# A change to a kernel

A Trainium2 kernel in Tile for eight cores. Each change is traced through the code before it is run; then its result is given, and at the end why.

## The inputs

From the reference program:

~~~python
kernel_name = 'mk_xattn_ffn_d2_seqx_r8_c8e7ea'
~~~

The reference program's inputs, by name, type and shape, before any split over the cores:

~~~text
x: bfloat16 [8, 128, 256]
ctx_2048: bfloat16 [8, 128, 256]
L0_xattn_ssm_kernel: bfloat16 [16, 256]
L0_xattn_D: bfloat16 [16]
L0_ffn_Wr: bfloat16 [256, 8]
L0_ffn_Wg: bfloat16 [8, 256, 256]
L0_ffn_Wu: bfloat16 [8, 256, 256]
L0_ffn_Wd: bfloat16 [8, 256, 256]
L1_xattn_theta_w: bfloat16 [64, 128]
L1_xattn_theta_b: bfloat16 [64]
L1_xattn_phi_w: bfloat16 [64, 128]
L1_xattn_phi_b: bfloat16 [64]
L1_xattn_g_w: bfloat16 [64, 128]
L1_xattn_g_b: bfloat16 [64]
L1_xattn_ln_gamma: bfloat16 [64, 256]
L1_xattn_ln_beta: bfloat16 [64, 256]
L1_xattn_out_w: bfloat16 [128, 64]
L1_xattn_out_b: bfloat16 [128]
L1_ffn_gate_w: bfloat16 [32, 256]
L1_ffn_w11: bfloat16 [32, 128, 256]
L1_ffn_w33: bfloat16 [32, 128, 256]
L1_ffn_w22: bfloat16 [32, 256, 128]
L1_ffn_sw1: bfloat16 [256, 256]
L1_ffn_sw2: bfloat16 [256, 256]
L1_ffn_sw3: bfloat16 [256, 256]
~~~

## The kernel

This version passes the check below.

~~~python
from concourse import mybir
import concourse.bass as bass
from concourse.kernels.custom_comms import mesh
A = mybir.ActivationFunctionType
O = mybir.AluOpType
X = mybir.AxisListType.X
BF = mybir.dt.bfloat16
HF = mybir.dt.float16
F32 = mybir.dt.float32
G = [list(range(8))]
S8 = ("core_a", "core_b", "hbm")
def input_shard_spec():
    r = {n: (S8, None, None) for n in ("x", "ctx_2048", "L1_ffn_w11", "L1_ffn_w33", "L1_ffn_w22")}
    for n in ("L1_ffn_sw1", "L1_ffn_sw3", "L1_ffn_sw2"):
        r[n] = (S8, None)
    return r
def kernel(tc, ins, outs):
    nc = tc.nc
    E = mybir.EngineType
    with tc.tile_pool(name="sb", bufs=1) as sb, tc.tile_pool(name="wk", bufs=2) as wk, tc.tile_pool(
        name="ps", bufs=2, space=bass.MemoryType.PSUM
    ) as ps, tc.tile_pool(name="acc", bufs=1, space=bass.MemoryType.PSUM) as accp, tc.tile_pool(
        name="dr", bufs=1, space=bass.MemoryType.DRAM
    ) as dr:
        wallA = sb.tile([128, 8, 4, 4, 128], BF, name="wallA")
        wallB = sb.tile([128, 8, 4, 256], BF, name="wallB")
        wallS = sb.tile([128, 8, 2, 96], BF, name="wallS")
        every = sb.tile([128, 8, 256], BF, name="every")
        with tc.collective(
            replica_groups=G, shared_outs=[wallA[:], wallB[:], wallS[:], every[:]], sems=5
        ) as co, tc.manual_schedule(engines={E.PE, E.Activation, E.Pool, E.DVE, E.SP}):
            body(tc, ins, outs, sb, wk, ps, accp, dr, wallA, wallB, wallS, every, co)
def body(tc, ins, outs, sb, wk, ps, accp, dr, wallA, wallB, wallS, every, co):
    nc = tc.nc
    V, S, P, T = nc.vector, nc.scalar, nc.gpsimd, nc.tensor
    ld = nc.sync.dma_start
    cnt = [0]
    def mtile(shape, dt, tag="m"):
        cnt[0] += 1
        return ps.tile(shape, dt, name=f"pm{cnt[0]}", tag=tag)
    def sbt(name, shape, dt):
        return sb.tile(shape, dt, name=name)
    ssm = ins["L0_xattn_ssm_kernel"]
    pad = dr.tile([16, 384], BF, name="pad")
    zr = sbt("zr", [16, 128], BF)
    V.memset(zr[:], 0.0)
    nc.scalar.dma_start(pad[:, 128:384], ssm[:, :])
    ctx = sbt("ctx", [128, 256], BF)
    ld(ctx[:], ins["ctx_2048"][0])
    ld(pad[:, 0:128], zr[:])
    x0 = sbt("x0", [128, 256], BF)
    ld(x0[:], ins["x"][0])
    raw = {}
    for n in ("w11", "w33", "w22"):
        raw[n] = sbt("raw" + n, [128, 4 * 256], BF)
    for n in ("w11", "w33"):
        ld(raw[n][:].rearrange("p (e d) -> p e d", e=4), ins["L1_ffn_" + n].rearrange("e i d -> i e d"))
    TT = sbt("TT", [128, 16, 256], BF)
    p_ap = pad[:, :]
    for k in range(4):
        src = bass.AP(p_ap.tensor, p_ap.offset + 1 + k * 4 * 384, [[1, 128], [384, 4], [1, 256]])
        ld(TT[:, k * 4 : k * 4 + 4, :], src)
    ld(
        raw["w22"][:].rearrange("p (e c i) -> p e c i", e=4, c=2),
        ins["L1_ffn_w22"].rearrange("e (c p) i -> p e c i", p=128),
    )
    shst = sbt("shst", [128, 256], BF)
    for k, n in enumerate(("sw1", "sw3", "sw2", "gate_w")):
        ld(shst[k * 32 : k * 32 + 32, :], ins["L1_ffn_" + n][:, :])
    thph = sbt("thph", [128, 128], BF)
    ld(thph[0:64, :], ins["L1_xattn_theta_w"][:, :])
    ld(thph[64:128, :], ins["L1_xattn_phi_w"][:, :])
    wr = sbt("wr", [128, 2, 8], BF)
    ld(wr[:], ins["L0_ffn_Wr"].rearrange("(c p) e -> p c e", p=128))
    Wg, Wu, Wd = (sbt(n, [128, 8, 2, 256], BF) for n in ("Wg", "Wu", "Wd"))
    for half in range(2):
        for t, n in ((Wg, "L0_ffn_Wg"), (Wu, "L0_ffn_Wu"), (Wd, "L0_ffn_Wd")):
            ld(t[:, half * 4 : half * 4 + 4], ins[n][half * 4 : half * 4 + 4].rearrange("e (c p) i -> p e c i", p=128))
    ident = sbt("ident", [128, 128], BF)
    P.memset(ident[:], 1.0)
    P.affine_select(ident[:], ident[:], pattern=[[-1, 128]], compare_op=O.is_equal, fill=0.0, base=0, channel_multiplier=1)
    Dc = sbt("Dc", [128, 1], BF)
    P.dma_start(Dc[:], ins["L0_xattn_D"][:].unsqueeze(1).to_broadcast([16, 8]))
    bd = sbt("bd", [128, 16, 8], BF)
    P.memset(bd[:], 1.0)
    P.affine_select(bd[:], bd[:], pattern=[[-8, 16], [0, 8]], compare_op=O.is_ge, fill=0.0, base=0, channel_multiplier=1)
    P.affine_select(bd[:], bd[:], pattern=[[8, 16], [0, 8]], compare_op=O.is_ge, fill=0.0, base=7, channel_multiplier=-1)
    mhalf = sbt("mhalf", [128, 1], F32)
    V.memset(mhalf[:], -0.5)
    ones64 = sbt("ones64", [64, 64], F32)
    V.memset(ones64[:], 1.0 / 64.0)
    dmy = sbt("dmy", [128, 4], F32)
    S.activation(dmy[:, 0:1], mhalf[:], A.Silu)
    identh = sbt("identh", [128, 128], HF)
    V.tensor_copy(identh[:], ident[:])
    ident256 = sbt("ident256", [128, 128], BF)
    V.tensor_scalar(ident256[:], ident[:], 256.0, None, op0=O.mult)
    ident16 = sbt("ident16", [128, 128], BF)
    V.tensor_scalar(ident16[:], ident[:], 16.0, None, op0=O.mult)
    def layernorm(src, dst, k, down=1.0):
        st = sbt(f"st{k}", [128, 6], F32)
        V.bn_stats(st[:], src)
        mv = sbt(f"mv{k}", [128, 2], F32)
        V.bn_aggr(mv[:], st[:])
        ve = sbt(f"ve{k}", [128, 1], F32)
        V.tensor_scalar(ve[:], mv[:, 1:2], 1e-5, down * down, op0=O.add, op1=O.mult)
        rs = sbt(f"rs{k}", [128, 1], F32)
        P.tensor_tensor(rs[:], ve[:], mhalf[:], op=O.pow)
        return lambda: V.tensor_scalar(dst, src, mv[:, 0:1], rs[:], op0=O.subtract, op1=O.mult)
    def transpose2(src, name, copy):
        pt = mtile([128, 2, 128], HF)
        for c in range(2):
            T.transpose(pt[:, c, :], src[:, c * 128 : (c + 1) * 128], identh[:])
        d = sbt(name, [128, 2, 128], HF)
        copy(d[:], pt[:])
        return d
    crev = sbt("crev", [128, 2, 128], BF)
    V.tensor_copy(crev[:, 0, :], ctx[:, 127::-1])
    V.tensor_copy(crev[:, 1, :], ctx[:, 255:127:-1])
    ctp = mtile([128, 2, 128], F32)
    for c in range(2):
        T.matmul(ctp[:, c, :], crev[:, c, :], ident[:], start=True, stop=True)
    ctxT = sbt("ctxT", [128, 2, 128], HF)
    S.mul(ctxT[:], ctp[:], 0.25)
    q = sbt("q", [128, 256], HF)
    lnq = layernorm(x0[:], q[:], 0, 16.0)
    kv = [sbt(f"kv{c}", [128, 16, 8, 8], HF) for c in range(2)]
    def mkkv(e, c, hf):
        cc = ctxT[:, c, hf * 64 : hf * 64 + 64].rearrange("p (h i) -> p h i", i=8)
        e.tensor_tensor(
            kv[c][:, hf * 8 : hf * 8 + 8],
            cc.unsqueeze(3).to_broadcast([128, 8, 8, 8]),
            cc.unsqueeze(2).to_broadcast([128, 8, 8, 8]),
            op=O.mult,
        )
    mkkv(V, 0, 0)
    lnq()
    mkkv(P, 1, 1)
    mkkv(V, 1, 0)
    mkkv(V, 0, 1)
    qT = transpose2(q, "qT", S.copy)
    ownA = sbt("ownA", [128, 4, 4, 128], BF)
    ownB = sbt("ownB", [128, 4, 256], BF)
    for hf in range(2):
        pt = mtile([128, 2, 4, 128], BF, tag="gu"[hf])
        for k in range(2):
            for w in range(2):
                for dc in range(2):
                    o = (hf * 2 + k) * 256 + dc * 128
                    T.transpose(pt[:, k, w * 2 + dc, :], raw[("w11", "w33")[w]][:, o : o + 128], ident[:])
        S.copy(ownA[:, hf * 2 : hf * 2 + 2], pt[:])
    wq = sbt("wq", [128, 256], HF)
    P.tensor_tensor(wq[:], ctx[:], q[:], op=O.mult)
    gwn = sbt("gwn", [64, 128], BF)
    P.dma_start(gwn[:], ins["L1_xattn_g_w"][:, :])
    outw = sbt("outw", [128, 64], BF)
    P.dma_start(outw[:], ins["L1_xattn_out_w"][:, :])
    sm = {}
    for n, r in (("theta_b", 64), ("out_b", 128), ("phi_b", 64), ("g_b", 64)):
        sm[n] = sbt(n, [r, 1], BF)
        P.dma_start(sm[n][:], ins["L1_xattn_" + n][:].unsqueeze(1))
    gamma, beta = sbt("gamma", [64, 256], BF), sbt("beta", [64, 256], BF)
    P.dma_start(gamma[:], ins["L1_xattn_ln_gamma"][:, :])
    P.dma_start(beta[:], ins["L1_xattn_ln_beta"][:, :])
    bdD = sbt("bdD", [128, 128], BF)
    V.tensor_scalar(bdD[:], bd[:].rearrange("p a b -> p (a b)"), Dc[:], None, op0=O.mult)
    dps = mtile([128, 256], F32)
    T.matmul(dps[:], bdD[:], wq[:], start=True, stop=True)
    dsb = sbt("dsb", [128, 256], HF)
    S.copy(dsb[:], dps[:])
    dt_ = sbt("dt_", [128, 256], HF)
    P.tensor_tensor(dt_[:], dsb[:], ctx[:], op=O.mult)
    x1p = accp.tile([128, 256], F32, name="x1p", tag="acc")
    T.matmul(x1p[:], ident[:], x0[:], start=True, stop=False, skip_group_check=True)
    prod = sbt("prod", [128, 2, 8, 16, 8], HF)
    for hf in range(2):
        for lc in range(2):
            yt = mtile([128, 8, 8, 8], F32, tag="g" if lc == 0 else "u")
            for h in range(8):
                hh = hf * 8 + h
                o = yt[:, h].rearrange("p i j -> p (i j)")
                r0 = kv[0][:, hh].rearrange("p i j -> p (i j)")
                r1 = kv[1][:, hh].rearrange("p i j -> p (i j)")
                if lc == 0:
                    T.matmul(o, TT[:, hh, 0:128], r0, start=True, stop=True)
                else:
                    T.matmul(o, TT[:, hh, 128:256], r0, start=True, stop=False)
                    T.matmul(o, TT[:, hh, 0:128], r1, start=False, stop=True)
            qv = qT[:, lc, hf * 64 : hf * 64 + 64].rearrange("p (h i) -> p h i", i=8)
            V.tensor_tensor(
                prod[:, lc, :, hf * 8 : hf * 8 + 8, :].rearrange("p i h j -> p h i j"),
                yt[:],
                qv.unsqueeze(3).to_broadcast([128, 8, 8, 8]),
                op=O.mult,
            )
    pt = mtile([128, 4, 256], BF, tag="g")
    for k in range(4):
        for c in range(2):
            o = k * 256 + c * 128
            T.transpose(pt[:, k, c * 128 : c * 128 + 128], raw["w22"][:, o : o + 128], ident[:])
    S.copy(ownB[:], pt[:])
    T.matmul(x1p[:], ident16[:], dt_[:], start=False, stop=False, skip_group_check=True)
    for lc in range(2):
        for i in range(8):
            T.matmul(
                x1p[:, lc * 128 : lc * 128 + 128],
                prod[:, lc, i].rearrange("p h j -> p (h j)"),
                ident256[:],
                start=False,
                stop=(i == 7),
                skip_group_check=True,
            )
    x1 = sbt("x1", [128, 256], F32)
    xn1 = sbt("xn1", [128, 256], HF)
    ln1 = layernorm(x1p[:], xn1[:], 1)
    S.copy(x1[:], x1p[:])
    ln1()
    def bcast(dst, src_, k, pat):
        co.remote_dma_broadcast_einops(dst, src_, remote_sem=co.sems[k], repeat=pat)
        co.wait_inc(co.sems[k], 16, acquire=[dst])
    for k in range(2):
        bcast(wallA[:, :, 2 * k : 2 * k + 2], ownA[:, 2 * k : 2 * k + 2], k, "R p k a f -> S p R k a f")
    bcast(wallB[:], ownB[:], 2, "R p a f -> S p R a f")
    xn1T = transpose2(xn1, "xn1T", V.tensor_copy)
    lp = mtile([128, 8], F32)
    for c in range(2):
        T.matmul(lp[:], xn1T[:, c, :], wr[:, c, :], start=(c == 0), stop=(c == 1))
    def up0(e2):
        gp = mtile([128, 2, 2, 128], F32, tag="g")
        up = mtile([128, 2, 2, 128], F32, tag="u")
        for W, pt in ((Wg, gp), (Wu, up)):
            for e in range(2):
                for c in range(2):
                    for hc in range(2):
                        T.matmul(
                            pt[:, c, e, :],
                            W[:, e2 * 2 + e, hc, c * 128 : c * 128 + 128],
                            xn1T[:, hc, :],
                            start=(hc == 0),
                            stop=(hc == 1),
                        )
        return gp, up
    lg = sbt("lg", [128, 8], F32)
    V.tensor_copy(lg[:], lp[:])
    m8 = sbt("m8", [128, 8], F32)
    V.max(m8[:], lg[:])
    nb = sbt("nb", [128, 1], F32)
    V.tensor_scalar(nb[:], m8[:, 0:1], m8[:, 1:2], -0.5, op0=O.add, op1=O.mult)
    th0 = sbt("th0", [128, 8], F32)
    S.activation(th0[:], lg[:], A.Tanh, bias=nb[:])
    sel = sbt("sel", [128, 8], F32)
    V.tensor_scalar(sel[:], lg[:], m8[:, 1:2], 0.5, op0=O.is_ge, op1=O.mult)
    c0 = sbt("c0", [128, 8], HF)
    V.scalar_tensor_tensor(c0[:], th0[:], 1.0, sel[:], op0=O.add, op1=O.mult)
    cb0 = sbt("cb0", [128, 8, 128], BF)
    y0 = accp.tile([128, 256], F32, name="y0", tag="acc2")
    fl = lambda t: t[:].rearrange("p c e t -> p c (e t)")
    def silu0(gp):
        sg = wk.tile([128, 2, 2, 128], BF, name="sg", tag="sg")
        S.activation(sg[:], gp[:], A.Silu)
        return sg
    def act0(e2, sg, up):
        cbv = cb0[:, e2 * 2 : e2 * 2 + 2, :].rearrange("p e t -> p (e t)").unsqueeze(1).to_broadcast([128, 2, 256])
        hu = wk.tile([128, 2, 2, 128], BF, name="hu", tag="hu")
        V.scalar_tensor_tensor(fl(hu), fl(sg), 7.0, cbv, op0=O.min, op1=O.mult)
        hc_ = wk.tile([128, 2, 2, 128], BF, name="hc_", tag="hc_")
        V.scalar_tensor_tensor(hc_[:], hu[:], -7.0, up[:], op0=O.max, op1=O.mult)
        return hc_
    def down0(e2, hc_):
        for e in range(2):
            for c in range(2):
                T.matmul(
                    y0[:],
                    hc_[:, c, e, :],
                    Wd[:, e2 * 2 + e, c, :],
                    start=(e2 == 0 and e == 0 and c == 0),
                    stop=(e2 == 3 and e == 1 and c == 1),
                )
    def cbc0(qd):
        cp = mtile([128, 4, 128], F32)
        for e in range(4):
            T.matmul(cp[:, e, :], c0[:, qd * 4 + e : qd * 4 + e + 1].to_broadcast([128, 128]), ident[:], start=True, stop=True)
        S.copy(cb0[:, qd * 4 : qd * 4 + 4, :], cp[:])
    p0 = up0(0)
    s0 = silu0(p0[0])
    p1 = up0(1)
    cbc0(0)
    s1 = silu0(p1[0])
    h0 = act0(0, s0, p0[1])
    p2 = up0(2)
    cbc0(1)
    h1 = act0(1, s1, p1[1])
    s2 = silu0(p2[0])
    p3 = up0(3)
    down0(0, h0)
    h2 = act0(2, s2, p2[1])
    s3 = silu0(p3[0])
    down0(1, h1)
    S.activation(dmy[:, 1:2], s3[:, 0, 0, 0:1], A.Exp)
    h3 = act0(3, s3, p3[1])
    smp = mtile([128, 576], BF)
    T.transpose(smp[:, 0:128], thph[:], ident[:])
    T.transpose(smp[:, 128:192], gwn[:], ident[:64, :64])
    for dc in range(2):
        T.transpose(smp[:, 192 + dc * 128 : 320 + dc * 128], shst[:, dc * 128 : dc * 128 + 128], ident[:])
    T.transpose(smp[:64, 448:576], outw[:], ident[:])
    smT = sbt("smT", [128, 192], BF)
    S.copy(smT[:], smp[:, 0:192])
    thp = mtile([64, 256], F32)
    T.matmul(thp[:], smT[:, 0:64], ctx[:], start=True, stop=True)
    down0(2, h2)
    ownS = sbt("ownS", [128, 2, 96], BF)
    gaT = sbt("gaT", [128, 2, 32], BF)
    shv = smp[:, 192:448].rearrange("p (a f) -> p a f", a=2)
    S.copy(ownS[:], shv[:, :, 0:96])
    S.copy(gaT[:], shv[:, :, 96:128])
    outwT = sbt("outwT", [64, 128], BF)
    S.copy(outwT[:], smp[:64, 448:576])
    theta = sbt("theta", [64, 256], HF)
    S.activation(theta[:], thp[:], A.Identity, bias=sm["theta_b"][:])
    ctxb = sbt("ctxb", [128, 256], F32)
    P.tensor_scalar(ctxb[:], ctx[:], sm["out_b"][:], None, op0=O.add)
    bcast(wallS[:], ownS[:], 3, "R p a f -> S p R a f")
    down0(3, h3)
    x2 = sbt("x2", [128, 256], F32)
    V.tensor_tensor(x2[:], y0[:], x1[:], op=O.add)
    xn2 = sb.tile([128, 256], HF, name="xn2")
    layernorm(x2[:], xn2[:], 2)()
    x2c = sb.tile([128, 256], F32, name="x2c")
    P.tensor_tensor(x2c[:], x2[:], ctxb[:], op=O.add)
    php = mtile([64, 256], F32)
    T.matmul(php[:], smT[:, 64:128], xn2[:], start=True, stop=True)
    phi = sb.tile([64, 256], HF, name="phi")
    V.tensor_scalar(phi[:], php[:], sm["phi_b"][:], None, op0=O.add)
    gxp = mtile([128, 2, 64], F32)
    for c in range(2):
        T.matmul(gxp[:, c, :], xn2[:, c * 128 : c * 128 + 128], smT[:, 128:192], start=True, stop=True)
    gx = sb.tile([128, 2, 64], HF, name="gx")
    S.copy(gx[:], gxp[:])
    scp = mtile([128, 2, 256], F32, tag="g")
    for c in range(2):
        T.matmul(scp[:, c, :], theta[:, c * 128 : c * 128 + 128], phi[:], start=True, stop=True)
    nmx = sb.tile([128, 2], F32, name="nmx")
    V.tensor_reduce(nmx[:], scp[:], axis=X, op=O.max, negate=True)
    pe = sb.tile([128, 2, 256], BF, name="pe")
    sme = sb.tile([128, 2], F32, name="sme")
    for c in range(2):
        S.activation(pe[:, c, :], scp[:, c, :], A.Exp, bias=nmx[:, c : c + 1], accum_out=sme[:, c : c + 1])
    S.activation(dmy[:, 2:3], sme[:, 1:2], A.Silu)
    rsm = sb.tile([128, 2], F32, name="rsm")
    V.reciprocal(rsm[:], sme[:])
    dg = sb.tile([128, 2, 128], BF, name="dg")
    for c in range(2):
        V.tensor_scalar(dg[:, c, :], ident[:], rsm[:, c : c + 1], None, op0=O.mult)
    ptp = mtile([128, 2, 256], F32, tag="u")
    pT = sb.tile([128, 2, 256], BF, name="pT")
    for sc in range(2):
        for c in range(2):
            T.matmul(ptp[:, sc, c * 128 : c * 128 + 128], pe[:, c, sc * 128 : sc * 128 + 128], dg[:, c, :], start=True, stop=True)
        (S.copy if sc == 0 else V.tensor_copy)(pT[:, sc, :], ptp[:, sc, :])
    txp = mtile([64, 256], F32)
    for sc in range(2):
        T.matmul(txp[:], gx[:, sc, :], pT[:, sc, :], start=(sc == 0), stop=(sc == 1))
    st = sb.tile([64, 6], F32, name="lst")
    V.bn_stats(st[:], txp[:])
    mv = sb.tile([64, 2], F32, name="lmv")
    V.bn_aggr(mv[:], st[:])
    sq = sb.tile([64, 2], F32, name="lsq")
    V.tensor_scalar(sq[:, 0:1], mv[:, 0:1], sm["g_b"][:], None, op0=O.add)
    V.scalar_tensor_tensor(sq[:, 1:2], sq[:, 0:1], sq[:, 0:1], mv[:, 1:2], op0=O.mult, op1=O.add)
    mmp = mtile([64, 2], F32)
    T.matmul(mmp[:], ones64[:], sq[:], start=True, stop=True)
    mm = sb.tile([64, 2], F32, name="mm")
    V.tensor_copy(mm[:], mmp[:])
    m2 = sb.tile([64, 1], F32, name="m2")
    V.scalar_tensor_tensor(m2[:], mm[:, 0:1], mm[:, 0:1], mm[:, 1:2], op0=O.mult, op1=O.subtract)
    vv = sb.tile([64, 1], F32, name="vv")
    V.tensor_scalar(vv[:], m2[:], -1.0, 1e-5, op0=O.mult, op1=O.add)
    lrs = sb.tile([64, 1], F32, name="lrs")
    P.tensor_tensor(lrs[:], vv[:], mhalf[:64, :], op=O.pow)
    gbm = sb.tile([64, 1], F32, name="gbm")
    V.tensor_scalar(gbm[:], mm[:, 0:1], -1.0, sm["g_b"][:], op0=O.mult, op1=O.add)
    z = sb.tile([64, 256], F32, name="z")
    V.scalar_tensor_tensor(z[:], txp[:], gbm[:], gamma[:], op0=O.add, op1=O.mult)
    z2 = sb.tile([64, 256], F32, name="z2")
    V.scalar_tensor_tensor(z2[:], z[:], lrs[:], beta[:], op0=O.mult, op1=O.add)
    hr = sb.tile([64, 256], BF, name="hr")
    V.tensor_scalar(hr[:], z2[:], 0.0, None, op0=O.max)
    wtp = mtile([128, 256], F32)
    T.matmul(wtp[:], outwT[:], hr[:], start=True, stop=True)
    x3 = sb.tile([128, 256], F32, name="x3")
    V.tensor_tensor(x3[:], wtp[:], x2c[:], op=O.add)
    xn3 = sb.tile([128, 256], HF, name="xn3")
    layernorm(x3[:], xn3[:], 3)()
    xn3T = transpose2(xn3, "xn3T", V.tensor_copy)
    gtp = mtile([128, 32], F32)
    for c in range(2):
        T.matmul(gtp[:], xn3T[:, c, :], gaT[:, c, :], start=(c == 0), stop=(c == 1))
    lg1 = sb.tile([128, 32], F32, name="lg1")
    V.tensor_copy(lg1[:], gtp[:])
    th1 = sb.tile([128, 32], F32, name="th1")
    S.activation(th1[:], lg1[:], A.Tanh, scale=0.5)
    sig = sb.tile([128, 32], F32, name="sig")
    V.tensor_scalar(sig[:], th1[:], 0.5, 0.5, op0=O.mult, op1=O.add)
    gm = sb.tile([128, 8], F32, name="gm")
    V.tensor_reduce(gm[:], lg1[:].rearrange("p (g k) -> p g k", k=4), axis=X, op=O.max)
    gs = sb.tile([128, 8], F32, name="gs")
    V.max(gs[:], gm[:])
    pen = sb.tile([128, 8], F32, name="pen")
    V.tensor_scalar(pen[:], gm[:], gs[:, 3:4], -1e30, op0=O.is_lt, op1=O.mult)
    ml = sb.tile([128, 32], F32, name="ml")
    V.tensor_tensor(
        ml[:].rearrange("p (g k) -> p g k", k=4),
        lg1[:].rearrange("p (g k) -> p g k", k=4),
        pen[:].unsqueeze(2).to_broadcast([128, 8, 4]),
        op=O.add,
    )
    t8 = sb.tile([128, 8], F32, name="t8")
    V.max(t8[:], ml[:])
    ws = sb.tile([128, 32], F32, name="ws")
    wsum = sb.tile([128, 1], F32, name="wsum")
    V.scalar_tensor_tensor(ws[:], ml[:], t8[:, 5:6], sig[:], op0=O.is_ge, op1=O.mult, accum_out=wsum[:])
    rw = sb.tile([128, 1], F32, name="rw")
    V.reciprocal(rw[:], wsum[:])
    c1 = sb.tile([128, 32], HF, name="c1")
    V.tensor_scalar(c1[:], ws[:], rw[:], 2.5, op0=O.mult, op1=O.mult)
    y1 = accp.tile([128, 256], F32, name="y1", tag="acc")
    hsh = sbt("hsh", [128, 2, 128], BF)
    hh = []
    def up1(gi):
        k, r0 = gi // 2, (gi % 2) * 4
        gp = mtile([128, 4, 128], F32, tag="g")
        up = mtile([128, 4, 128], F32, tag="u")
        for wi, pt in ((0, gp), (2, up)):
            for e in range(4):
                for dc in range(2):
                    T.matmul(pt[:, e, :], wallA[:, r0 + e, k, wi + dc, :], xn3T[:, dc, :], start=(dc == 0), stop=(dc == 1))
        return gp, up
    def cbc1(gi):
        k, r0 = gi // 2, (gi % 2) * 4
        cp = mtile([128, 4, 128], F32)
        for e in range(4):
            ce = (r0 + e) * 4 + k
            T.matmul(cp[:, e, :], c1[:, ce : ce + 1].to_broadcast([128, 128]), ident[:], start=True, stop=True)
        cb = wk.tile([128, 4, 128], BF, name="cb", tag="cb")
        S.copy(cb[:], cp[:])
        return cb
    def act1(gi, gp, up, cb):
        sg = wk.tile([128, 4, 128], BF, name="sg4", tag="sg4")
        S.activation(sg[:], gp[:], A.Silu)
        hu = wk.tile([128, 4, 128], BF, name="hu4", tag="hu4")
        V.tensor_tensor(hu[:], sg[:], up[:], op=O.mult)
        hc_ = sbt(f"hc4_{gi}", [128, 4, 128], BF)
        V.tensor_tensor(hc_[:], hu[:], cb[:], op=O.mult)
        hh.append(hc_)
    def down1(gi):
        k, r0 = gi // 2, (gi % 2) * 4
        for e in range(4):
            T.matmul(y1[:], hh[gi][:, e, :], wallB[:, r0 + e, k, :], start=(gi == 0 and e == 0), stop=False)
    s13 = sbt("s13", [128, 2, 2, 256], BF)
    for wi in range(2):
        P.tensor_copy(
            s13[:, wi].rearrange("p a (r f) -> p r a f", f=32), wallS[:, :, :, wi * 32 : wi * 32 + 32]
        )
    pp = up1(0)
    for gi in range(8):
        cb = cbc1(gi)
        nx = up1(gi + 1) if gi < 7 else None
        act1(gi, *pp, cb)
        pp = nx
        if gi >= 4:
            down1(gi - 4)
    gp = mtile([128, 4, 128], F32, tag="g")
    up = mtile([128, 4, 128], F32, tag="u")
    for wi, pt in ((0, gp), (1, up)):
        for e in range(2):
            for dc in range(2):
                T.matmul(
                    pt[:, e, :],
                    s13[:, wi, dc, e * 128 : e * 128 + 128],
                    xn3T[:, dc, :],
                    start=(dc == 0),
                    stop=(dc == 1),
                )
    sgs = sbt("sgs", [128, 2, 128], BF)
    S.activation(sgs[:], gp[:, 0:2, :], A.Silu)
    V.tensor_tensor(hsh[:], sgs[:], up[:, 0:2, :], op=O.mult)
    for gi in range(4, 8):
        down1(gi)
    for c in range(2):
        T.matmul(y1[:], hsh[:, c, :], wallS[:, :, c, 64:96], start=False, stop=(c == 1))
    x4 = sbt("x4", [128, 256], BF)
    V.tensor_tensor(x4[:], y1[:], x3[:], op=O.add)
    bcast(every[:], x4[:], 4, "R p f -> S p R f")
    ld(outs[0].rearrange("b p l -> p b l"), every[:])
~~~

## The check

Each version is built for the chip and then run in the instruction-level simulator with its race detector on. The run must end, and the outputs must be finite and agree with the reference within bounds. A version can fail by a data race, a semaphore race, a deadlock, NaN or inf, wrong values, a read of memory that it has not written, or a refusal by the build. The simulator fills memory that was never written with NaN and refuses most reads of bytes that still belong to an earlier tile. Tile gives a tile its slot at its first write; tiles of one tag take their slots in the order in which the code first writes them, while other ready work may be reordered; a deadlock over slots is found when the kernel is built.

## Change 1, to the kernel above

~~~diff
--- before.py
+++ after.py
@@ -27,7 +27,7 @@
         wallS = sb.tile([128, 8, 2, 96], BF, name="wallS")
         every = sb.tile([128, 8, 256], BF, name="every")
         with tc.collective(
-            replica_groups=G, shared_outs=[wallA[:], wallB[:], wallS[:], every[:]], sems=5
+            replica_groups=G, shared_outs=[wallA[:], wallB[:], wallS[:], every[:]], sems=6
         ) as co, tc.manual_schedule(engines={E.PE, E.Activation, E.Pool, E.DVE, E.SP}):
             body(tc, ins, outs, sb, wk, ps, accp, dr, wallA, wallB, wallS, every, co)
 def body(tc, ins, outs, sb, wk, ps, accp, dr, wallA, wallB, wallS, every, co):
@@ -60,6 +60,12 @@
     for k in range(4):
         src = bass.AP(p_ap.tensor, p_ap.offset + 1 + k * 4 * 384, [[1, 128], [384, 4], [1, 256]])
         ld(TT[:, k * 4 : k * 4 + 4, :], src)
+    wr = sbt("wr", [128, 2, 8], BF)
+    ld(wr[:], ins["L0_ffn_Wr"].rearrange("(c p) e -> p c e", p=128))
+    Wg, Wu, Wd = (sbt(n, [128, 8, 2, 256], BF) for n in ("Wg", "Wu", "Wd"))
+    for half in range(2):
+        for t, n in ((Wg, "L0_ffn_Wg"), (Wu, "L0_ffn_Wu"), (Wd, "L0_ffn_Wd")):
+            ld(t[:, half * 4 : half * 4 + 4], ins[n][half * 4 : half * 4 + 4].rearrange("e (c p) i -> p e c i", p=128))
     ld(
         raw["w22"][:].rearrange("p (e c i) -> p e c i", e=4, c=2),
         ins["L1_ffn_w22"].rearrange("e (c p) i -> p e c i", p=128),
@@ -70,12 +76,6 @@
     thph = sbt("thph", [128, 128], BF)
     ld(thph[0:64, :], ins["L1_xattn_theta_w"][:, :])
     ld(thph[64:128, :], ins["L1_xattn_phi_w"][:, :])
-    wr = sbt("wr", [128, 2, 8], BF)
-    ld(wr[:], ins["L0_ffn_Wr"].rearrange("(c p) e -> p c e", p=128))
-    Wg, Wu, Wd = (sbt(n, [128, 8, 2, 256], BF) for n in ("Wg", "Wu", "Wd"))
-    for half in range(2):
-        for t, n in ((Wg, "L0_ffn_Wg"), (Wu, "L0_ffn_Wu"), (Wd, "L0_ffn_Wd")):
-            ld(t[:, half * 4 : half * 4 + 4], ins[n][half * 4 : half * 4 + 4].rearrange("e (c p) i -> p e c i", p=128))
     ident = sbt("ident", [128, 128], BF)
     P.memset(ident[:], 1.0)
     P.affine_select(ident[:], ident[:], pattern=[[-1, 128]], compare_op=O.is_equal, fill=0.0, base=0, channel_multiplier=1)
@@ -87,6 +87,13 @@
     P.affine_select(bd[:], bd[:], pattern=[[8, 16], [0, 8]], compare_op=O.is_ge, fill=0.0, base=7, channel_multiplier=-1)
     mhalf = sbt("mhalf", [128, 1], F32)
     V.memset(mhalf[:], -0.5)
+    fz = sbt("fz", [128, 512], BF)
+    V.memset(fz[:], 0.5)
+    onesr = sbt("onesr", [128, 256], BF)
+    V.memset(onesr[:], 1.0)
+    def warm(t, n):
+        for _ in range(n):
+            T.matmul(t[:], fz[:, 0:128], fz[:], start=True, stop=True, skip_group_check=True)
     ones64 = sbt("ones64", [64, 64], F32)
     V.memset(ones64[:], 1.0 / 64.0)
     dmy = sbt("dmy", [128, 4], F32)
@@ -95,18 +102,32 @@
     V.tensor_copy(identh[:], ident[:])
     ident256 = sbt("ident256", [128, 128], BF)
     V.tensor_scalar(ident256[:], ident[:], 256.0, None, op0=O.mult)
+    identF = sbt("identF", [128, 128], F32)
+    V.tensor_copy(identF[:], ident[:])
     ident16 = sbt("ident16", [128, 128], BF)
     V.tensor_scalar(ident16[:], ident[:], 16.0, None, op0=O.mult)
-    def layernorm(src, dst, k, down=1.0):
+    def lnstats(src, k):
         st = sbt(f"st{k}", [128, 6], F32)
         V.bn_stats(st[:], src)
         mv = sbt(f"mv{k}", [128, 2], F32)
         V.bn_aggr(mv[:], st[:])
-        ve = sbt(f"ve{k}", [128, 1], F32)
-        V.tensor_scalar(ve[:], mv[:, 1:2], 1e-5, down * down, op0=O.add, op1=O.mult)
         rs = sbt(f"rs{k}", [128, 1], F32)
-        P.tensor_tensor(rs[:], ve[:], mhalf[:], op=O.pow)
-        return lambda: V.tensor_scalar(dst, src, mv[:, 0:1], rs[:], op0=O.subtract, op1=O.mult)
+        V.tensor_scalar(mv[:, 1:2], mv[:, 1:2], 1e-5, None, op0=O.add)
+        P.tensor_tensor(rs[:], mv[:, 1:2], mhalf[:], op=O.pow)
+        return mv, rs
+    def center(src, mv, k):
+        xc = sbt(f"xc{k}", [128, 256], HF)
+        V.tensor_scalar(xc[:], src, mv[:, 0:1], None, op0=O.subtract)
+        return xc
+    def normT(xc, rs, k):
+        dgr = sbt(f"dgr{k}", [128, 128], HF)
+        V.tensor_scalar(dgr[:], identh[:], rs[:], None, op0=O.mult)
+        pt = mtile([128, 2, 128], F32)
+        d = sbt(f"xnT{k}", [128, 2, 128], HF)
+        for c in range(2):
+            T.matmul(pt[:, c, :], xc[:, c * 128 : (c + 1) * 128], dgr[:], start=True, stop=True)
+            (V.tensor_copy if c == 0 else S.copy)(d[:, c, :], pt[:, c, :])
+        return d
     def transpose2(src, name, copy):
         pt = mtile([128, 2, 128], HF)
         for c in range(2):
@@ -123,7 +144,8 @@
     ctxT = sbt("ctxT", [128, 2, 128], HF)
     S.mul(ctxT[:], ctp[:], 0.25)
     q = sbt("q", [128, 256], HF)
-    lnq = layernorm(x0[:], q[:], 0, 16.0)
+    mv0, rs0 = lnstats(x0[:], 0)
+    rq = sbt("rq", [128, 1], F32)
     kv = [sbt(f"kv{c}", [128, 16, 8, 8], HF) for c in range(2)]
     def mkkv(e, c, hf):
         cc = ctxT[:, c, hf * 64 : hf * 64 + 64].rearrange("p (h i) -> p h i", i=8)
@@ -134,7 +156,8 @@
             op=O.mult,
         )
     mkkv(V, 0, 0)
-    lnq()
+    V.tensor_scalar(rq[:], rs0[:], 1.0 / 16.0, None, op0=O.mult)
+    V.tensor_scalar(q[:], x0[:], mv0[:, 0:1], rq[:], op0=O.subtract, op1=O.mult)
     mkkv(P, 1, 1)
     mkkv(V, 1, 0)
     mkkv(V, 0, 1)
@@ -156,9 +179,12 @@
     outw = sbt("outw", [128, 64], BF)
     P.dma_start(outw[:], ins["L1_xattn_out_w"][:, :])
     sm = {}
-    for n, r in (("theta_b", 64), ("out_b", 128), ("phi_b", 64), ("g_b", 64)):
+    for n, r in (("theta_b", 64), ("phi_b", 64)):
         sm[n] = sbt(n, [r, 1], BF)
         P.dma_start(sm[n][:], ins["L1_xattn_" + n][:].unsqueeze(1))
+    outbr, gbr = sbt("outbr", [1, 128], BF), sbt("gbr", [1, 64], BF)
+    P.dma_start(outbr[:], ins["L1_xattn_out_b"][:].unsqueeze(0))
+    P.dma_start(gbr[:], ins["L1_xattn_g_b"][:].unsqueeze(0))
     gamma, beta = sbt("gamma", [64, 256], BF), sbt("beta", [64, 256], BF)
     P.dma_start(gamma[:], ins["L1_xattn_ln_gamma"][:, :])
     P.dma_start(beta[:], ins["L1_xattn_ln_beta"][:, :])
@@ -193,12 +219,6 @@
                 qv.unsqueeze(3).to_broadcast([128, 8, 8, 8]),
                 op=O.mult,
             )
-    pt = mtile([128, 4, 256], BF, tag="g")
-    for k in range(4):
-        for c in range(2):
-            o = k * 256 + c * 128
-            T.transpose(pt[:, k, c * 128 : c * 128 + 128], raw["w22"][:, o : o + 128], ident[:])
-    S.copy(ownB[:], pt[:])
     T.matmul(x1p[:], ident16[:], dt_[:], start=False, stop=False, skip_group_check=True)
     for lc in range(2):
         for i in range(8):
@@ -211,17 +231,16 @@
                 skip_group_check=True,
             )
     x1 = sbt("x1", [128, 256], F32)
-    xn1 = sbt("xn1", [128, 256], HF)
-    ln1 = layernorm(x1p[:], xn1[:], 1)
+    mv1, rs1 = lnstats(x1p[:], 1)
+    xc1 = center(x1p[:], mv1, 1)
     S.copy(x1[:], x1p[:])
-    ln1()
+    xn1T = normT(xc1, rs1, 1)
     def bcast(dst, src_, k, pat):
         co.remote_dma_broadcast_einops(dst, src_, remote_sem=co.sems[k], repeat=pat)
         co.wait_inc(co.sems[k], 16, acquire=[dst])
-    for k in range(2):
+    def bcastA(k):
         bcast(wallA[:, :, 2 * k : 2 * k + 2], ownA[:, 2 * k : 2 * k + 2], k, "R p k a f -> S p R k a f")
-    bcast(wallB[:], ownB[:], 2, "R p a f -> S p R a f")
-    xn1T = transpose2(xn1, "xn1T", V.tensor_copy)
+    bcastA(0)
     lp = mtile([128, 8], F32)
     for c in range(2):
         T.matmul(lp[:], xn1T[:, c, :], wr[:, c, :], start=(c == 0), stop=(c == 1))
@@ -273,7 +292,7 @@
                     y0[:],
                     hc_[:, c, e, :],
                     Wd[:, e2 * 2 + e, c, :],
-                    start=(e2 == 0 and e == 0 and c == 0),
+                    start=False,
                     stop=(e2 == 3 and e == 1 and c == 1),
                 )
     def cbc0(qd):
@@ -282,150 +301,174 @@
             T.matmul(cp[:, e, :], c0[:, qd * 4 + e : qd * 4 + e + 1].to_broadcast([128, 128]), ident[:], start=True, stop=True)
         S.copy(cb0[:, qd * 4 : qd * 4 + 4, :], cp[:])
     p0 = up0(0)
+    T.matmul(y0[:], identF[:], x1[:], start=True, stop=False)
     s0 = silu0(p0[0])
+    cbc0(0)
     p1 = up0(1)
-    cbc0(0)
+    h0 = act0(0, s0, p0[1])
     s1 = silu0(p1[0])
-    h0 = act0(0, s0, p0[1])
+    cbc0(1)
     p2 = up0(2)
-    cbc0(1)
     h1 = act0(1, s1, p1[1])
     s2 = silu0(p2[0])
-    p3 = up0(3)
     down0(0, h0)
-    h2 = act0(2, s2, p2[1])
-    s3 = silu0(p3[0])
-    down0(1, h1)
-    S.activation(dmy[:, 1:2], s3[:, 0, 0, 0:1], A.Exp)
-    h3 = act0(3, s3, p3[1])
     smp = mtile([128, 576], BF)
     T.transpose(smp[:, 0:128], thph[:], ident[:])
     T.transpose(smp[:, 128:192], gwn[:], ident[:64, :64])
     for dc in range(2):
         T.transpose(smp[:, 192 + dc * 128 : 320 + dc * 128], shst[:, dc * 128 : dc * 128 + 128], ident[:])
     T.transpose(smp[:64, 448:576], outw[:], ident[:])
-    smT = sbt("smT", [128, 192], BF)
-    S.copy(smT[:], smp[:, 0:192])
-    thp = mtile([64, 256], F32)
-    T.matmul(thp[:], smT[:, 0:64], ctx[:], start=True, stop=True)
-    down0(2, h2)
+    p3 = up0(3)
+    h2 = act0(2, s2, p2[1])
     ownS = sbt("ownS", [128, 2, 96], BF)
     gaT = sbt("gaT", [128, 2, 32], BF)
     shv = smp[:, 192:448].rearrange("p (a f) -> p a f", a=2)
     S.copy(ownS[:], shv[:, :, 0:96])
-    S.copy(gaT[:], shv[:, :, 96:128])
+    bcast(wallS[:], ownS[:], 3, "R p a f -> S p R a f")
+    bcastA(1)
+    s3 = silu0(p3[0])
+    S.activation(dmy[:, 1:2], s3[:, 0, 0, 0:1], A.Exp)
+    down0(1, h1)
+    pt = mtile([128, 4, 256], BF, tag="g")
+    for k in range(4):
+        for c in range(2):
+            o = k * 256 + c * 128
+            T.transpose(pt[:, k, c * 128 : c * 128 + 128], raw["w22"][:, o : o + 128], ident[:])
+    h3 = act0(3, s3, p3[1])
+    smT = sbt("smT", [128, 192], BF)
+    S.copy(smT[:], smp[:, 0:192])
     outwT = sbt("outwT", [64, 128], BF)
     S.copy(outwT[:], smp[:64, 448:576])
+    down0(2, h2)
+    thp = mtile([64, 256], F32)
+    T.matmul(thp[:], smT[:, 0:64], ctx[:], start=True, stop=True)
     theta = sbt("theta", [64, 256], HF)
     S.activation(theta[:], thp[:], A.Identity, bias=sm["theta_b"][:])
-    ctxb = sbt("ctxb", [128, 256], F32)
-    P.tensor_scalar(ctxb[:], ctx[:], sm["out_b"][:], None, op0=O.add)
-    bcast(wallS[:], ownS[:], 3, "R p a f -> S p R a f")
+    S.copy(gaT[:], shv[:, :, 96:128])
+    S.copy(ownB[:], pt[:])
+    bcast(wallB[:], ownB[:], 2, "R p a f -> S p R a f")
+    x3p = accp.tile([128, 256], F32, name="x3p", tag="acc")
+    T.matmul(x3p[:], ident[:], ctx[:], start=True, stop=False)
+    T.matmul(x3p[:], outbr[:], onesr[0:1, :], start=False, stop=False)
     down0(3, h3)
+    mv2, rs2 = lnstats(y0[:], 2)
+    xc2 = center(y0[:], mv2, 2)
     x2 = sbt("x2", [128, 256], F32)
-    V.tensor_tensor(x2[:], y0[:], x1[:], op=O.add)
-    xn2 = sb.tile([128, 256], HF, name="xn2")
-    layernorm(x2[:], xn2[:], 2)()
-    x2c = sb.tile([128, 256], F32, name="x2c")
-    P.tensor_tensor(x2c[:], x2[:], ctxb[:], op=O.add)
+    S.copy(x2[:], y0[:])
+    pgT = sbt("pgT", [128, 128], HF)
+    V.tensor_scalar(pgT[:], smT[:, 64:192], rs2[:], None, op0=O.mult)
     php = mtile([64, 256], F32)
-    T.matmul(php[:], smT[:, 64:128], xn2[:], start=True, stop=True)
-    phi = sb.tile([64, 256], HF, name="phi")
+    T.matmul(php[:], pgT[:, 0:64], xc2[:], start=True, stop=True)
+    phi = sbt("phi", [64, 256], HF)
     V.tensor_scalar(phi[:], php[:], sm["phi_b"][:], None, op0=O.add)
     gxp = mtile([128, 2, 64], F32)
     for c in range(2):
-        T.matmul(gxp[:, c, :], xn2[:, c * 128 : c * 128 + 128], smT[:, 128:192], start=True, stop=True)
-    gx = sb.tile([128, 2, 64], HF, name="gx")
+        T.matmul(gxp[:, c, :], xc2[:, c * 128 : c * 128 + 128], pgT[:, 64:128], start=True, stop=False)
+        T.matmul(gxp[:, c, :], onesr[0:1, 0:128], gbr[:], start=False, stop=True)
+    gx = sbt("gx", [128, 2, 64], HF)
     S.copy(gx[:], gxp[:])
     scp = mtile([128, 2, 256], F32, tag="g")
     for c in range(2):
         T.matmul(scp[:, c, :], theta[:, c * 128 : c * 128 + 128], phi[:], start=True, stop=True)
-    nmx = sb.tile([128, 2], F32, name="nmx")
+    stp = mtile([128, 2, 256], F32, tag="u")
+    for sc in range(2):
+        T.matmul(stp[:, sc, :], phi[:, sc * 128 : sc * 128 + 128], theta[:], start=True, stop=False, skip_group_check=True)
+    T.matmul(x3p[:], identF[:], x2[:], start=False, stop=False)
+    nmx = sbt("nmx", [128, 2], BF)
     V.tensor_reduce(nmx[:], scp[:], axis=X, op=O.max, negate=True)
-    pe = sb.tile([128, 2, 256], BF, name="pe")
-    sme = sb.tile([128, 2], F32, name="sme")
-    for c in range(2):
-        S.activation(pe[:, c, :], scp[:, c, :], A.Exp, bias=nmx[:, c : c + 1], accum_out=sme[:, c : c + 1])
-    S.activation(dmy[:, 2:3], sme[:, 1:2], A.Silu)
-    rsm = sb.tile([128, 2], F32, name="rsm")
-    V.reciprocal(rsm[:], sme[:])
-    dg = sb.tile([128, 2, 128], BF, name="dg")
-    for c in range(2):
-        V.tensor_scalar(dg[:, c, :], ident[:], rsm[:, c : c + 1], None, op0=O.mult)
-    ptp = mtile([128, 2, 256], F32, tag="u")
-    pT = sb.tile([128, 2, 256], BF, name="pT")
+    pT = sbt("pT", [128, 2, 256], BF)
     for sc in range(2):
         for c in range(2):
-            T.matmul(ptp[:, sc, c * 128 : c * 128 + 128], pe[:, c, sc * 128 : sc * 128 + 128], dg[:, c, :], start=True, stop=True)
-        (S.copy if sc == 0 else V.tensor_copy)(pT[:, sc, :], ptp[:, sc, :])
-    txp = mtile([64, 256], F32)
+            T.matmul(
+                stp[:, sc, c * 128 : c * 128 + 128],
+                nmx[:, c : c + 1].to_broadcast([128, 128]),
+                ident[:],
+                start=False,
+                stop=True,
+                skip_group_check=True,
+            )
+        S.activation(pT[:, sc, :], stp[:, sc, :], A.Exp)
+    S.activation(dmy[:, 2:3], pT[:, 1, 0:1], A.Silu)
+    txp = mtile([64, 2, 256], F32)
     for sc in range(2):
-        T.matmul(txp[:], gx[:, sc, :], pT[:, sc, :], start=(sc == 0), stop=(sc == 1))
-    st = sb.tile([64, 6], F32, name="lst")
-    V.bn_stats(st[:], txp[:])
-    mv = sb.tile([64, 2], F32, name="lmv")
-    V.bn_aggr(mv[:], st[:])
-    sq = sb.tile([64, 2], F32, name="lsq")
-    V.tensor_scalar(sq[:, 0:1], mv[:, 0:1], sm["g_b"][:], None, op0=O.add)
-    V.scalar_tensor_tensor(sq[:, 1:2], sq[:, 0:1], sq[:, 0:1], mv[:, 1:2], op0=O.mult, op1=O.add)
+        T.matmul(txp[:, 0, :], onesr[:, 0:64], pT[:, sc, :], start=(sc == 0), stop=(sc == 1), skip_group_check=True)
+        T.matmul(txp[:, 1, :], gx[:, sc, :], pT[:, sc, :], start=(sc == 0), stop=(sc == 1), skip_group_check=True)
+    rsm = sbt("rsm", [64, 256], F32)
+    V.reciprocal(rsm[:], txp[:, 0, :])
+    tx = sbt("tx", [64, 256], F32)
+    V.tensor_tensor(tx[:], txp[:, 1, :], rsm[:], op=O.mult)
+    st = sbt("lst", [64, 6], F32)
+    V.bn_stats(st[:], tx[:])
+    sq = sbt("sq", [64, 2], F32)
+    V.bn_aggr(sq[:], st[:])
+    V.scalar_tensor_tensor(sq[:, 1:2], sq[:, 0:1], sq[:, 0:1], sq[:, 1:2], op0=O.mult, op1=O.add)
     mmp = mtile([64, 2], F32)
     T.matmul(mmp[:], ones64[:], sq[:], start=True, stop=True)
-    mm = sb.tile([64, 2], F32, name="mm")
-    V.tensor_copy(mm[:], mmp[:])
-    m2 = sb.tile([64, 1], F32, name="m2")
-    V.scalar_tensor_tensor(m2[:], mm[:, 0:1], mm[:, 0:1], mm[:, 1:2], op0=O.mult, op1=O.subtract)
-    vv = sb.tile([64, 1], F32, name="vv")
-    V.tensor_scalar(vv[:], m2[:], -1.0, 1e-5, op0=O.mult, op1=O.add)
-    lrs = sb.tile([64, 1], F32, name="lrs")
+    ngm = sbt("ngm", [64, 1], F32)
+    V.tensor_scalar(ngm[:], mmp[:, 0:1], -1.0, None, op0=O.mult)
+    vv = sbt("vv", [64, 1], F32)
+    e2 = sbt("e2", [64, 1], F32)
+    V.tensor_scalar(e2[:], mmp[:, 1:2], 1e-5, None, op0=O.add)
+    V.scalar_tensor_tensor(vv[:], mmp[:, 0:1], ngm[:], e2[:], op0=O.mult, op1=O.add)
+    lrs = sbt("lrs", [64, 1], F32)
     P.tensor_tensor(lrs[:], vv[:], mhalf[:64, :], op=O.pow)
-    gbm = sb.tile([64, 1], F32, name="gbm")
-    V.tensor_scalar(gbm[:], mm[:, 0:1], -1.0, sm["g_b"][:], op0=O.mult, op1=O.add)
-    z = sb.tile([64, 256], F32, name="z")
-    V.scalar_tensor_tensor(z[:], txp[:], gbm[:], gamma[:], op0=O.add, op1=O.mult)
-    z2 = sb.tile([64, 256], F32, name="z2")
+    z = sbt("z", [64, 256], F32)
+    V.scalar_tensor_tensor(z[:], tx[:], ngm[:], gamma[:], op0=O.add, op1=O.mult)
+    z2 = sbt("z2", [64, 256], F32)
     V.scalar_tensor_tensor(z2[:], z[:], lrs[:], beta[:], op0=O.mult, op1=O.add)
-    hr = sb.tile([64, 256], BF, name="hr")
+    hr = sbt("hr", [64, 256], BF)
     V.tensor_scalar(hr[:], z2[:], 0.0, None, op0=O.max)
-    wtp = mtile([128, 256], F32)
-    T.matmul(wtp[:], outwT[:], hr[:], start=True, stop=True)
-    x3 = sb.tile([128, 256], F32, name="x3")
-    V.tensor_tensor(x3[:], wtp[:], x2c[:], op=O.add)
-    xn3 = sb.tile([128, 256], HF, name="xn3")
-    layernorm(x3[:], xn3[:], 3)()
-    xn3T = transpose2(xn3, "xn3T", V.tensor_copy)
+    T.matmul(x3p[:], outwT[:], hr[:], start=False, stop=True)
+    mv3, rs3 = lnstats(x3p[:], 3)
+    xc3 = center(x3p[:], mv3, 3)
+    x3 = sbt("x3", [128, 256], F32)
+    S.copy(x3[:], x3p[:])
+    s13 = sbt("s13", [128, 2, 2, 256], BF)
+    for wi in range(2):
+        P.tensor_copy(
+            s13[:, wi].rearrange("p a (r f) -> p r a f", f=32), wallS[:, :, :, wi * 32 : wi * 32 + 32]
+        )
+    xn3T = normT(xc3, rs3, 3)
     gtp = mtile([128, 32], F32)
     for c in range(2):
         T.matmul(gtp[:], xn3T[:, c, :], gaT[:, c, :], start=(c == 0), stop=(c == 1))
-    lg1 = sb.tile([128, 32], F32, name="lg1")
-    V.tensor_copy(lg1[:], gtp[:])
-    th1 = sb.tile([128, 32], F32, name="th1")
-    S.activation(th1[:], lg1[:], A.Tanh, scale=0.5)
-    sig = sb.tile([128, 32], F32, name="sig")
+    gp = mtile([128, 4, 128], F32, tag="g")
+    up = mtile([128, 4, 128], F32, tag="u")
+    for wi, pt in ((0, gp), (1, up)):
+        for e in range(2):
+            for dc in range(2):
+                T.matmul(
+                    pt[:, e, :], s13[:, wi, dc, e * 128 : e * 128 + 128], xn3T[:, dc, :], start=(dc == 0), stop=(dc == 1)
+                )
+    th1 = sbt("th1", [128, 32], F32)
+    S.activation(th1[:], gtp[:], A.Tanh, scale=0.5)
+    gm = sbt("gm", [128, 8], F32)
+    gv = gtp[:].rearrange("p (g k) -> p g k", k=4)
+    V.tensor_reduce(gm[:], gv, axis=X, op=O.max)
+    gs = sbt("gs", [128, 8], F32)
+    V.max(gs[:], gm[:])
+    sig = sbt("sig", [128, 32], F32)
     V.tensor_scalar(sig[:], th1[:], 0.5, 0.5, op0=O.mult, op1=O.add)
-    gm = sb.tile([128, 8], F32, name="gm")
-    V.tensor_reduce(gm[:], lg1[:].rearrange("p (g k) -> p g k", k=4), axis=X, op=O.max)
-    gs = sb.tile([128, 8], F32, name="gs")
-    V.max(gs[:], gm[:])
-    pen = sb.tile([128, 8], F32, name="pen")
+    pen = sbt("pen", [128, 8], F32)
     V.tensor_scalar(pen[:], gm[:], gs[:, 3:4], -1e30, op0=O.is_lt, op1=O.mult)
-    ml = sb.tile([128, 32], F32, name="ml")
+    ml = sbt("ml", [128, 32], F32)
     V.tensor_tensor(
-        ml[:].rearrange("p (g k) -> p g k", k=4),
-        lg1[:].rearrange("p (g k) -> p g k", k=4),
-        pen[:].unsqueeze(2).to_broadcast([128, 8, 4]),
-        op=O.add,
+        ml[:].rearrange("p (g k) -> p g k", k=4), gv, pen[:].unsqueeze(2).to_broadcast([128, 8, 4]), op=O.add
     )
-    t8 = sb.tile([128, 8], F32, name="t8")
+    sgs = sbt("sgs", [128, 2, 128], BF)
+    S.activation(sgs[:], gp[:, 0:2, :], A.Silu)
+    t8 = sbt("t8", [128, 8], F32)
     V.max(t8[:], ml[:])
-    ws = sb.tile([128, 32], F32, name="ws")
-    wsum = sb.tile([128, 1], F32, name="wsum")
+    ws = sbt("ws", [128, 32], F32)
+    wsum = sbt("wsum", [128, 1], F32)
     V.scalar_tensor_tensor(ws[:], ml[:], t8[:, 5:6], sig[:], op0=O.is_ge, op1=O.mult, accum_out=wsum[:])
-    rw = sb.tile([128, 1], F32, name="rw")
+    rw = sbt("rw", [128, 1], F32)
     V.reciprocal(rw[:], wsum[:])
-    c1 = sb.tile([128, 32], HF, name="c1")
+    c1 = sbt("c1", [128, 32], HF)
     V.tensor_scalar(c1[:], ws[:], rw[:], 2.5, op0=O.mult, op1=O.mult)
+    hsh = sbt("hsh", [128, 2, 128], BF)
+    V.tensor_tensor(hsh[:], sgs[:], up[:, 0:2, :], op=O.mult)
     y1 = accp.tile([128, 256], F32, name="y1", tag="acc")
-    hsh = sbt("hsh", [128, 2, 128], BF)
     hh = []
     def up1(gi):
         k, r0 = gi // 2, (gi % 2) * 4
@@ -443,53 +486,46 @@
             ce = (r0 + e) * 4 + k
             T.matmul(cp[:, e, :], c1[:, ce : ce + 1].to_broadcast([128, 128]), ident[:], start=True, stop=True)
         cb = wk.tile([128, 4, 128], BF, name="cb", tag="cb")
-        S.copy(cb[:], cp[:])
-        return cb
-    def act1(gi, gp, up, cb):
+        return cb, cp
+    def silu1(gp):
         sg = wk.tile([128, 4, 128], BF, name="sg4", tag="sg4")
         S.activation(sg[:], gp[:], A.Silu)
+        return sg
+    def mul1(gi, sg, up):
         hu = wk.tile([128, 4, 128], BF, name="hu4", tag="hu4")
         V.tensor_tensor(hu[:], sg[:], up[:], op=O.mult)
+        return hu
+    def cmul1(gi, hu, cb):
         hc_ = sbt(f"hc4_{gi}", [128, 4, 128], BF)
         V.tensor_tensor(hc_[:], hu[:], cb[:], op=O.mult)
         hh.append(hc_)
     def down1(gi):
         k, r0 = gi // 2, (gi % 2) * 4
         for e in range(4):
-            T.matmul(y1[:], hh[gi][:, e, :], wallB[:, r0 + e, k, :], start=(gi == 0 and e == 0), stop=False)
-    s13 = sbt("s13", [128, 2, 2, 256], BF)
-    for wi in range(2):
-        P.tensor_copy(
-            s13[:, wi].rearrange("p a (r f) -> p r a f", f=32), wallS[:, :, :, wi * 32 : wi * 32 + 32]
-        )
+            T.matmul(y1[:], hh[gi][:, e, :], wallB[:, r0 + e, k, :], start=False, stop=(gi == 7 and e == 3))
     pp = up1(0)
+    sgc = silu1(pp[0])
+    T.matmul(y1[:], identF[:], x3[:], start=True, stop=False)
     for gi in range(8):
-        cb = cbc1(gi)
         nx = up1(gi + 1) if gi < 7 else None
-        act1(gi, *pp, cb)
+        cb, cp = cbc1(gi)
+        hu = mul1(gi, sgc, pp[1])
+        S.copy(cb[:], cp[:])
+        if nx:
+            sgc = silu1(nx[0])
+        cmul1(gi, hu, cb)
         pp = nx
-        if gi >= 4:
-            down1(gi - 4)
-    gp = mtile([128, 4, 128], F32, tag="g")
-    up = mtile([128, 4, 128], F32, tag="u")
-    for wi, pt in ((0, gp), (1, up)):
-        for e in range(2):
-            for dc in range(2):
-                T.matmul(
-                    pt[:, e, :],
-                    s13[:, wi, dc, e * 128 : e * 128 + 128],
-                    xn3T[:, dc, :],
-                    start=(dc == 0),
-                    stop=(dc == 1),
-                )
-    sgs = sbt("sgs", [128, 2, 128], BF)
-    S.activation(sgs[:], gp[:, 0:2, :], A.Silu)
-    V.tensor_tensor(hsh[:], sgs[:], up[:, 0:2, :], op=O.mult)
-    for gi in range(4, 8):
+        if gi >= 3:
+            down1(gi - 3)
+    for c in range(2):
+        T.matmul(y1[:], hsh[:, c, :], wallS[:, :, c, 64:96], start=False, stop=False)
+    for gi in range(5, 8):
         down1(gi)
-    for c in range(2):
-        T.matmul(y1[:], hsh[:, c, :], wallS[:, :, c, 64:96], start=False, stop=(c == 1))
     x4 = sbt("x4", [128, 256], BF)
-    V.tensor_tensor(x4[:], y1[:], x3[:], op=O.add)
-    bcast(every[:], x4[:], 4, "R p f -> S p R f")
-    ld(outs[0].rearrange("b p l -> p b l"), every[:])
+    for h in range(2):
+        V.tensor_copy(x4[h * 64 : h * 64 + 64, :], y1[h * 64 : h * 64 + 64, :])
+    for h in range(2):
+        bcast(every[h * 64 : h * 64 + 64], x4[h * 64 : h * 64 + 64, :], 4 + h, "R p f -> S p R f")
+    ov = outs[0].rearrange("b p l -> p b l")
+    for h in range(2):
+        ld(ov[h * 64 : h * 64 + 64], every[h * 64 : h * 64 + 64])
~~~

### Trace

1. The diff in order.
 - `sems=5` becomes `sems=6`: one more collective semaphore.
 - `wr`, `Wg`, `Wu`, `Wd` loads move earlier on the SP queue.
 - New SBUF tiles `fz`, `onesr`, `identF`; `warm` is defined and not called.
 - `layernorm` is split into `lnstats`, `center` and `normT`; `normT` uses tag "m".
 - `rq` replaces the scaled variance for `q`; `out_b` and `g_b` become rows `outbr`, `gbr`.
 - The w22 transposes move later, on tag "g"; the broadcasts are reordered.
 - `y0` starts from `identF` times `x1`; `x3p` is added on tag "acc".
 - Softmax: `stp` [128,2,256] F32 on "u", bf16 `nmx`, `txp` [64,2,256] F32 on "m", `rsm`, `tx`.
 - The LN tail uses `ngm`, `e2`, `vv`; gating reads `gtp` directly.
 - The shared expert moves ahead of the routed loop, which is re-pipelined; `y1` starts from `x3`.
 - The output is broadcast in two 64-partition halves on semaphores 4 and 5.

2. Semaphores. `bcastA(0)` uses 0, `wallS` 3, `bcastA(1)` 1, `wallB` 2, and the halves use `4 + h`, so 4 and 5. That is six indices, 0 to 5, matching `sems=6`. Each has one broadcast and one `co.wait_inc(co.sems[k], 16, ...)`, in the same order on every core. The internals of the broadcast, including how eight senders make 16 on 64 partitions, are left out. Nothing printed shows a second increment on any index.

3. PSUM budget. "m", "g", "u" with `bufs=2` give six banks, and "acc", "acc2" give two, eight in all. `txp` is 2×256×4 = 2048 bytes, one bank; `stp` is also 2048 bytes, one bank. `pt` for w22 is 4×256×2 = 2048 bytes. All fit.

4. Does the shared "acc" slot deadlock? The order is `x1p`, `x3p`, `y1`. `x1p` is last read by `S.copy(x1[:], x1p[:])`, long before `T.matmul(x3p[:], ident[:], ctx[:], start=True, ...)`. `x3p` is last read by `S.copy(x3[:], x3p[:])`, before the `y1` matmul that itself reads `x3`. No cycle.

5. Layer 0 slots. `p0` takes g1/u1 and `p1` g2/u2. `p2` needs `s0` and `h0`; both are issued earlier, and `h0` needs only `cbc0(0)`, also earlier. `p3` needs `s1` and `h1`, both earlier. `pt` on "g" takes the slot `s2` drained. `hc_` has two slots: `h2` needs `down0(0)` and `h3` needs `down0(1)`, both issued first. `smp` stays in one "m" slot until `S.copy(gaT...)`; `thp` takes the other, and `php` follows `gaT`. Closed.

6. Layer 1 loop. Trip 0: `up1(1)`, `cbc1(0)`, `mul1(0)`, the `cb` copy, `silu1` of group 1, `cmul1(0)`. Trip 3: `up1(4)` needs the slots of group 2, freed by its silu in trip 1 and by `mul1(2)` in trip 2; `down1(0)` runs. Trip 7: `nx` is None and `down1(4)` runs; then `hsh`, then 5, 6, 7. Every group appears once, and `stop` falls at `gi == 7 and e == 3`, the last `y1` matmul. `up1(1)` takes the shared expert's slots, whose reads `sgs` and `hsh` come before the loop. Closed.

7. Arithmetic of the rewrites. `normT` gives out[l,p] = xc[p,l]·rs[p], the transposed normalised row. `rq` = rs/16 equals ((var+eps)·256)^-0.5. `pgT` scales weight row d by `rs2[d]`, which matches normalising `xc2`. `x3p` sums `ctx`, `out_b` as a K=1 outer product, `x2` and the projection, which are the old terms. `vv` = E2 + eps − mean². These agree with the removed lines. The x·64 partition slices of `x4` start at 0 and 64, and `x4` is written from the same partitions of `y1`.

8. New operands. `identF` and `x1` are both F32, as `ones64` and `sq` already are. `V.tensor_tensor(tx[:], txp[:, 1, :], rsm[:], ...)` has one PSUM tensor input, as VectorE requires. Pool's `pow` reads only SBUF. `nmx` is a bf16 output of a max reduction: a maximum does not accumulate, so only its final rounding counts, and that cancels in the ratio. Whether the builder objects to the dtype is not shown.

9. `normT` writes `pt[:, 1, :]` by PE while VectorE copies `pt[:, 0, :]`. One tile in one bank: Tile orders two engines on one bank of one tensor. Closed.

10. Are groups within one bank kept intact? For `stp`:
 `T.matmul(stp[:, sc, :], phi[...], theta[:], start=True, stop=False, skip_group_check=True)` for sc = 0, then sc = 1.
 Both halves are columns 0–255 and 256–511 of one bank, all four quadrants. The Trainium skill's PSUM page states that a matmul with `first_mm` clears the written-bits of the whole 2 KiB bank over the quadrants it writes, and that a later matmul without it overwrites where the bit is clear.
 - sc = 0: bits set on 0–255, data = scores.
 - sc = 1: bits of all 512 columns cleared, then set on 256–511. Columns 0–255 keep data with bits clear.

11. Next, `nmx[:, c : c + 1].to_broadcast([128, 128])` times `ident` goes into `stp[:, sc, c * 128 : ...]` with `start=False`. For sc = 0 the bits are clear, so both c blocks overwrite: `stp[:, 0, :]` becomes −max[n] alone and the scores are gone. For sc = 1 the bits are set and the add happens. `S.activation(pT[:, sc, :], stp[:, sc, :], A.Exp)` therefore gives exp(−max) for the first 128 keys, as if their scores were 0. `skip_group_check=True` only silences the group check; it restores no bits.

12. `txp` has the same shape of fault. sc = 0: `txp[:, 0, :]` starts, then `txp[:, 1, :]` starts and clears the bits of the first half. sc = 1: `txp[:, 0, :]` with `start=False` finds bits clear and overwrites, so the denominator holds only the second 128 keys. `txp[:, 1, :]` still has its bits, so the numerator holds all 256. A uniform factor near 2 would be mostly absorbed by the later norm over all 64×256 elements, but the denominator varies with n.

13. Can the damage vanish? `xc2` is centred along the 256 positions, so the plain mean over positions of `gx` is just `g_b`; the attention signal lies in the differences of weights, and step 11 makes half of them constant. The norm that follows then rescales what remains. Input scales are not printed, so the size of the error is not certain, but every value is finite: exp(−max) and a positive denominator.

14. Other interleaved groups: `gxp` finishes each c (start, then accumulate) before the next start. `x1p`, `x3p`, `y0` and `y1` each have one `start=True` in their own bank. `gp`/`up` close each region before the next start. Only `stp` and `txp` break.

15. Weighing: semaphores, slots and operands close. The `stp` clear is certain on every schedule, since PE writes land in issue order, and the `txp` clear adds to it. No error is raised by the chip for this, so the forecast is finite attention weights that are wrong and outputs that miss the reference. The remaining doubt is tolerance, and a builder check on bf16 `nmx`.

Verdict before the run: it gives wrong values (chance of passing: 17 in 100).

### Result

The version produced NaN or inf.

~~~text
concourse.bass_interp.WorkerFailure: Worker process crashed during simulation: 3 (exit code 1), 6 (exit code 1)
Worker 3 raised bass_rust.NonfiniteError: rsm_584 has 128 nonfinite elements, 0.78125%
(The other workers' errors are in this exception's `raised`, and on stderr.)
~~~

## Trying a fix

Step 12 found it: the denominator covers only the last 128 keys. Worker 3's 128 nonfinite elements are 0.78125% of `rsm` [64, 256], likely two query columns over 64 rows where that half-sum underflowed. Worker 6's error is not printed. Step 11's clear in `stp` needs mending too.

~~~diff
--- before.py
+++ after.py
@@ -372,6 +372,4 @@
         T.matmul(scp[:, c, :], theta[:, c * 128 : c * 128 + 128], phi[:], start=True, stop=True)
     stp = mtile([128, 2, 256], F32, tag="u")
-    for sc in range(2):
-        T.matmul(stp[:, sc, :], phi[:, sc * 128 : sc * 128 + 128], theta[:], start=True, stop=False, skip_group_check=True)
     T.matmul(x3p[:], identF[:], x2[:], start=False, stop=False)
     nmx = sbt("nmx", [128, 2], BF)
@@ -379,4 +377,5 @@
     pT = sbt("pT", [128, 2, 256], BF)
     for sc in range(2):
+        T.matmul(stp[:, sc, :], phi[:, sc * 128 : sc * 128 + 128], theta[:], start=True, stop=False, skip_group_check=True)
         for c in range(2):
             T.matmul(
@@ -393,4 +392,5 @@
     for sc in range(2):
         T.matmul(txp[:, 0, :], onesr[:, 0:64], pT[:, sc, :], start=(sc == 0), stop=(sc == 1), skip_group_check=True)
+    for sc in range(2):
         T.matmul(txp[:, 1, :], gx[:, sc, :], pT[:, sc, :], start=(sc == 0), stop=(sc == 1), skip_group_check=True)
     rsm = sbt("rsm", [64, 256], F32)
~~~

Each half of `stp` and of `txp` now finishes accumulating before the next `start=True` clears the bank's bits, and that clear leaves data alone. The denominator then includes the maximal key, whose exponential is near 1 up to the bf16 rounding, so it cannot be zero. The second `phi` matmul waits for the first half's Exp, which needs only earlier PE work, so no cycle arises. The doubt left is tolerance, or a fault in the later half of the rewrite. Chance of passing: 85 in 100.

The patched version passed the check.

The pass confirms that finishing each accumulation before the next `start=True` in its bank cures the fault; the patched version was not run on a chip. The `stp` and `txp` hunks were not tested apart, so neither is proven alone. The patch gives up the early `phi` matmul of the second half, which now waits for the first half's Exp. That sums of zero from underflow made the nonfinite reciprocals is likely but not shown, since neither scores nor sums are printed.

## Why change 1 failed

The deciding rule is from the Trainium skill's PSUM page: a matmul with `first_mm` clears the written-bits of the whole 2 KiB bank over its quadrants, and a later matmul without it overwrites where a bit is clear. Before the change `txp` was a single group in its bank, and each `ptp` block was one start-and-stop matmul, so no open sum could lose its bits.

On a chip this would also do harm: the printed flags discard partial sums, and the page measured that overwrite on trn2 with no error raised; whether inf appears there is not run.

The trace in hindsight. Steps 10 to 12 reached the cause, and the bit bookkeeping there holds. Step 13 went wrong: "every value is finite: exp(−max) and a positive denominator". Positivity was assumed in exact arithmetic and not checked against underflow. Step 12 had already stated that the denominator "holds only the second 128 keys", while `nmx` is a maximum over all 256. The guarantee of a term near 1 in each sum therefore goes away whenever the maximum sits in the first half, and `V.reciprocal` follows with no floor. That was enough to put NaN or inf beside wrong values before the run, though the input scale that decides between them is not printed. Step 13 also took `exp(−max)` as finite without bounding a negative maximum. Step 15 carried the error of step 13 into its forecast of "finite attention weights" and left underflow out of its remaining doubts.

In the patched version each half of `stp` and of `txp` is complete before the next clear, which is the property that step 14 found in `gxp`.

To carry over. When a change opens two accumulation groups in one PSUM bank and quadrant, replay the written-bits for every `start`. If a softmax denominator loses some keys, ask whether it can underflow to 0 before a reciprocal.
